# A change to a kernel

A Trainium2 kernel in raw Bass. Each change is traced through the code before it is run; then its result is given, and at the end why.

## The inputs

From the reference program:

~~~python
kernel_name = 'mk_adaln_d1_jaxref_r4_21b4d1'
~~~

The reference program's inputs, by name, type and shape:

~~~text
L0_attn_x: float32 [1, 4096, 512]
L0_attn_w_qkv: float32 [512, 1536]
L0_attn_w_out: float32 [512, 512]
L0_attn_ln_scale: float32 [32]
L0_attn_ln_bias: float32 [32]
L0_ffn_w_gate: float32 [512, 2048]
L0_ffn_w_up: float32 [512, 2048]
L0_ffn_w_down: float32 [2048, 512]
L0_c: float32 [1, 512]
L0_wmod: float32 [512, 3072]
~~~

## The kernel

This version passes the check below. Parts that the changes do not touch are left out, as marked.

~~~python
from contextlib import ExitStack
import numpy as np
import concourse.bass as bass
from concourse import mybir
# ... lines 5 to 13 stand in the diff
H = 16
D = E // H
INNER = 2048
KT = E // P
NB = N // P
CHUNK = 512
NCH = N // CHUNK
BPC = CHUNK // P
HPG = P // D
NG = H // HPG
EPS = 1e-5
START = 1
ROPE_BASE = 10000.0
def setup_phase(nc, keep, ins):
    with ExitStack() as ctx:
        sb = lambda name, shape, dt=F32: ctx.enter_context(nc.sbuf_tensor(name, shape, dt))
        sem = lambda name: ctx.enter_context(nc.semaphore(name))
        ident, gate_a, gate_b, cols = keep["ident"], keep["gate_a"], keep["gate_b"], keep["cols"]
        c_col = sb("c_col", [P, KT])
        silu_c = sb("silu_c", [P, KT])
        silu_wide = sb("silu_wide", [P, KT, P])
        wmod = sb("wmod", [P, KT, 6 * E])
        mod = sb("mod", [P, 6, E])
        gate_abs = sb("gate_abs", [P, 2, E])
        gate_neg = sb("gate_neg", [P, 2, E])
        gate_sign = sb("gate_sign", [P, 2, E])
        picked = sb("picked", [P, 4 * KT, P])
        mod_ps = [ctx.enter_context(nc.psum_tensor(f"mod_ps{s}", [P, E], F32)) for s in range(6)]
# ... lines 42 to 54 left out
        def _(sp):
            sp.dma_start(c_col[:, :], ins["c"].rearrange("o (k p) -> p (o k)", p=P), allow_slow_non_contiguous=True).then_inc(c_loaded, 16)
            for s in range(6):
                sp.dma_start(wmod[:, :, s * E:(s + 1) * E], wmod_v[:, :, s * E:(s + 1) * E]).then_inc(wmod_loaded[s], 16)
            for h in range(HPG):
                sp.dma_start(keep["qk_scale"][h * D:(h + 1) * D, :], ins["ln_scale"].unsqueeze(1)).then_inc(cols_loaded, 16)
                sp.dma_start(keep["qk_bias"][h * D:(h + 1) * D, :], ins["ln_bias"].unsqueeze(1)).then_inc(cols_loaded, 16)
# ... lines 62 to 80 left out
        def _(pe):
            pe.wait_ge(wide_done, 1)
            for s in range(6):
                pe.wait_ge(wmod_loaded[s], 16)
                for k in range(KT):
                    mm = pe.matmul(mod_ps[s][:, :], silu_wide[:, k, :], wmod[:, k, s * E:(s + 1) * E],
# ... lines 87 to 89 left out
        def _(dve):
# ... lines 91 to 98 left out
            steps = 0
# ... lines 100 to 110 left out
def projection_phase(nc, keep, ins, qk_scr, v_scr):
    with ExitStack() as ctx:
        sb = lambda name, shape, dt=F32: ctx.enter_context(nc.sbuf_tensor(name, shape, dt))
        pb = lambda name, shape: ctx.enter_context(nc.psum_tensor(name, shape, F32))
        sem = lambda name: ctx.enter_context(nc.semaphore(name))
        ident, cols, eps = keep["ident"], keep["cols"], keep["eps"]
# ... lines 117 to 120 left out
        x_in = [sb(f"x_in{i}", [P, E]) for i in range(2)]
# ... lines 122 to 126 left out
        xn = [sb(f"xn{i}", [P, E]) for i in range(2)]
        hT = [sb(f"hT{i}", [P, KT, P]) for i in range(2)]
# ... lines 129 to 148 left out
        x_loaded = [sem(f"x_loaded{i}") for i in range(2)]
# ... lines 150 to 154 left out
        xn_ready = sem("xn_ready")
        xT_ready = sem("xT_ready")
        hT_ready = sem("hT_ready")
# ... lines 158 to 170 left out
        turned = sem("turned")
# ... lines 172 to 177 left out
        x_v = ins["x"].rearrange("o (t p) e -> (o t) p e", p=P)
# ... lines 179 to 184 left out
        def steps(eng, step):
# ... lines 186 to 192 left out
        def wait(eng, s, value):
            if not isinstance(value, int) or value > 0:
                eng.wait_ge(s, value)
        def dmas(t, par):
            return (t - par) * 8
# ... lines 198 to 226 left out
        def _(pe):
            def step(s, par):
                if live(s + 1):
# ... lines 230 to 232 left out
                    for k in range(KT):
                        mm = pe.transpose(xT_ps[:, k, :], xn[1 - par][:, k * P:(k + 1) * P], ident[:, :])
                    mm.then_inc(xT_ready, 1)
                if live(s - 3):
# ... lines 237 to 239 left out
                    for c in range(QK // P):
                        mm = pe.transpose(qkT_ps[:, c * P:(c + 1) * P], qkn[:, c * HPG:(c + 1) * HPG, :], ident[:, :])
                    mm.then_inc(turned, 1)
                if live(s):
# ... lines 244 to 247 left out
                    for c in range(2):
                        for k in range(KT):
                            mm = pe.matmul(qk_ps[par][:, c * H:(c + 1) * H, :], hT[par][:, k, :],
# ... lines 251 to 253 left out
                    for k in range(KT):
                        mm = pe.matmul(v_ps[:, :], hT[par][:, k, :], wqkv[:, k, 2 * E:3 * E],
# ... lines 256 to 330 left out
        def _(act):
            def step(s, par):
                odd = 1 - par
                if live(s - 2):
# ... lines 335 to 337 left out
                    act.activation(csq[:, :, :], cent[par][:, :, :], ACT.Square).then_inc(csq_ready, 1)
                if live(s - 3):
                    t = s - 3
                    wait(act, turned, t + 1)
                    wait(act, round_ready, t)
                    wait(act, rest_ready, t)
                    act.activation(qkT[:, :], qkT_ps[:, :], ACT.Identity, bias=keep["qk_bias"][:, :],
                                   scale=keep["qk_scale"][:, :]).then_inc(qkT_ready, 1)
                if live(s - 1):
                    t = s - 1
                    wait(act, v_summed, t + 1)
                    wait(act, v_stored[odd], dmas(t, odd))
                    act.activation(v_out[odd][:, :], v_ps[:, :], ACT.Copy).then_inc(v_ready, 1)
                if live(s - 2):
                    t = s - 2
                    wait(act, hvar_ready, t + 1)
                    act.activation(hstd[:, :], hvar[:, :], ACT.Sqrt, bias=eps[:, :], scale=1.0 / D).then_inc(hstd_ready, 1)
                if live(s + 2):
                    t = s + 2
                    wait(act, xstat_done, t * 2 + 2)
                    act.activation(x_std[:, :], x_mv[:, 1:2], ACT.Sqrt, bias=eps[:, :]).then_inc(xstd_done, 1)
            steps(act, step)
        @block.gpsimd
        def _(pool):
            def step(s, par):
                odd = 1 - par
                if live(s - 1):
# ... lines 365 to 368 left out
                    pool.tensor_tensor(rot[:, :, :], rot_cos[:, :, :], rot_sin[:, :, :], ALU.add).then_inc(rot_ready, 1)
                if live(s - 3):
                    t = s - 3
                    wait(pool, round_ready, t + 1)
                    wait(pool, rest_stored[odd], dmas(t, odd))
                    pool.tensor_tensor(qk_rest[odd][:, :, :].rearrange("p c n -> p (c n)"), qkT[:, :],
                                       qk_round[odd][:, :, :].rearrange("p c n -> p (c n)").bitcast(F32),
                                       ALU.subtract).then_inc(rest_ready, 1)
                if live(s - 1):
                    t = s - 1
                    wait(pool, hmean_ready, t + 1)
                    wait(pool, qkn_ready, t - 1)
                    wait(pool, csq_ready, t - 1)
# ... lines 382 to 388 stand in the diff
        QBUF, SQBUF, POWBUF, LAG = 4, 3, 5, 3
        PAIR = 2
        HALVES = HPG // PAIR
        k_stack = sb("k_stack", [P, HPG, N], F32R)
        v_grp = sb("v_grp", [P, NB, P])
        q_stack = [sb(f"q_stack{i}", [P, HPG, CHUNK], F32R) for i in range(QBUF)]
        squares = [sb(f"squares{i}", [P, PAIR, CHUNK]) for i in range(SQBUF)]
        powers = [sb(f"powers{i}", [P, PAIR, CHUNK]) for i in range(POWBUF)]
# ... lines 397 to 402 stand in the diff
        k_loaded = [sem(f"k_loaded{c}") for c in range(NCH)]
        q_loaded = [sem(f"q_loaded{i}") for i in range(QBUF)]
        kv_free = sem("kv_free")
        q_free = sem("q_free")
# ... lines 407 to 409 left out
        masked_ready = sem("masked_ready")
        select_open = sem("select_open")
        powers_ready = sem("powers_ready")
        powers_used = sem("powers_used")
# ... lines 414 to 419 stand in the diff
        chunk_end = [max(u for u, x in enumerate(half_steps) if x[0] == j) for j in range(NCH)]
        last_use = {max(u for u, x in enumerate(half_steps) if x[1] == BPC * c + BPC - 1): c for c in range(NCH)}
        def first_query(u):
            j, i, _ = half_steps[u]
            return max(0, i - BPC * j) * P
        k_src = qk_scr[:, E:2 * E, :].rearrange("a (g h d) n -> a g d h n", g=NG, h=HPG)
# ... lines 426 to 431 stand in the diff
        block = ctx.enter_context(nc.Block())
        @block.sync
        def _(sp):
            with sp.Fori(0, NG) as g:
                for c in range(NCH):
                    sp.wait_ge(kv_free, g * NCH + (c + 1))
                    for a, part in enumerate(K_PARTS):
                        sp.dma_start(k_stack[a * D:(a + 1) * D, :, c * CHUNK:(c + 1) * CHUNK].bitcast(F32),
                                     k_src[part, g, :, :, c * CHUNK:(c + 1) * CHUNK]).then_inc(k_loaded[c], 16)
                    sp.dma_start(v_grp[:, c * BPC:(c + 1) * BPC, :],
                                 v_src[g, :, c * BPC:(c + 1) * BPC, :]).then_inc(k_loaded[c], 16)
                    sp.wait_ge(ones_ready, 1)
                    sp.wait_ge(q_free, g * NCH + (c + 1))
# ... lines 445 to 450 stand in the diff
            pe.sem_inc(kv_free, NCH)
            pe.sem_inc(q_free, QBUF)
            pe.wait_ge(ones_ready, 1)
            def scores(g, u):
                j, i, half = half_steps[u]
                n0 = first_query(u)
                if i == 0 and half == 0:
                    pe.wait_ge(q_loaded[j % QBUF], (g * (NCH // QBUF) + (j // QBUF + 1)) * (16 * len(Q_PARTS)))
                if i == BPC * j and half == 0:
                    pe.wait_ge(k_loaded[j], (g + 1) * (16 * KV_DMAS))
                pe.wait_ge(squares_ready, g * U + max(u - 1, 0) + START)
                for h in range(PAIR):
                    hh = half * PAIR + h
                    mm = pe.matmul(score_ps[u % 2][:, h, n0:], k_stack[:, hh, i * P:(i + 1) * P],
                                   q_stack[j % QBUF][:, hh, n0:], start=True, stop=True)
                mm.then_inc(scores_ready, 1)
            def weigh(g, st):
                j, i, _ = half_steps[HALVES * st]
                n0 = first_query(HALVES * st)
                first, last = i == 0, i == BPC * (j + 1) - 1
                if first:
                    pe.wait_ge(att_ready, g * NCH + max(j - 1, 0) + START)
                for half in range(HALVES):
                    u = HALVES * st + half
                    pe.wait_ge(powers_ready, g * U + (u + 1) + START)
                    for h in range(PAIR):
                        hh = half * PAIR + h
                        mm = pe.matmul(num_ps[j % 2][hh * D:(hh + 1) * D, n0:], v_grp[:, i, hh * D:(hh + 1) * D],
                                       powers[u % POWBUF][:, h, n0:], start=first, stop=last)
                if HALVES * st + 1 in last_use:
                    mm.then_inc(kv_free, 1)
                for half in range(HALVES):
                    u = HALVES * st + half
                    for h in range(PAIR):
                        hh = half * PAIR + h
                        mm = pe.matmul(den_ps[j % 2][hh * D:(hh + 1) * D, n0:], ones[:, :],
                                       powers[u % POWBUF][:, h, n0:], start=first, stop=last)
                        if h == 0 and u in chunk_end:
                            mm.then_inc(q_free, 1)
                    mm.then_inc(powers_used, 1)
            with pe.Fori(0, NG) as g:
# ... lines 492 to 498 left out
        def _(act):
            act.sem_inc(squares_ready, START)
            with act.Fori(0, NG) as g:
                for u in range(U):
                    n0 = first_query(u)
                    act.wait_ge(scores_ready, g * U + (u + 1))
                    act.wait_ge(powers_ready, g * U + max(u - SQBUF + 1, 0) + START)
                    act.activation(squares[u % SQBUF][:, :, n0:], score_ps[u % 2][:, :, n0:], ACT.Square).then_inc(squares_ready, 1)
        @block.gpsimd
        def _(pool):
            with pool.Fori(0, NG) as g:
                for n, u in enumerate(diagonals):
                    n0 = first_query(u)
                    pool.wait_ge(squares_ready, g * U + (u + 1) + START)
                    pool.sem_inc(select_open, 1)
                    corner = squares[u % SQBUF][:, :, n0:n0 + P]
                    pool.affine_select(out=corner, in_=corner, compare_op=ALU.is_ge, fill=0.0, base=0,
                                       pattern=[[0, PAIR], [1, P]], channel_multiplier=-1).then_inc(masked_ready, 1)
                    if u in chunk_end:
# ... lines 518 to 523 stand in the diff
        def _(dve):
            dve.sem_inc(powers_ready, START)
            dve.sem_inc(att_ready, START)
            dve.memset(ones[:, :], 1.0).then_inc(ones_ready, 1)
            def normalise(g, j):
                dve.wait_ge(powers_used, g * U + (chunk_end[j] + 1) + START)
                dve.reciprocal(inv_den[:, :], den_ps[j % 2][:, :]).then_inc(inverse_ready, 1)
                dve.wait_ge(inverse_ready, g * NCH + (j + 1))
                if j >= 2:
                    dve.wait_ge(att_stored[j % 2], (g * (NCH // 2) + j // 2) * 16)
                dve.tensor_tensor(att[j % 2][:, :], num_ps[j % 2][:, :], inv_den[:, :], ALU.mult).then_inc(att_ready, 1)
            with dve.Fori(0, NG) as g:
                for u in range(U):
                    j, i, half = half_steps[u]
                    n0 = first_query(u)
                    if u in diagonals:
                        dve.wait_ge(masked_ready, g * len(diagonals) + (diagonals.index(u) + 1))
                    else:
                        dve.wait_ge(squares_ready, g * U + (u + 1) + START)
                    dve.wait_ge(powers_used, g * U + max(u - POWBUF + 1, 0) + START)
                    sq = squares[u % SQBUF][:, :, n0:]
# ... lines 545 to 592 stand in the diff
        norm_open = sem("norm_open")
        std_ready = sem("std_ready")
# ... lines 595 to 600 stand in the diff
        hid_ready = sem("hid_ready")
        size_ready = sem("size_ready")
# ... lines 603 to 783 stand in the diff
    att_scr = nc.dram_tensor("att_scr", [E, N], F32).ap()
    with ExitStack() as ctx:
        sb = lambda name, shape: ctx.enter_context(nc.sbuf_tensor(name, shape, F32))
        keep = {
            "ident": sb("ident", [P, P]),
            "gate_a": sb("gate_a", [P, E]),
            "gate_b": sb("gate_b", [P, E]),
            "cols": sb("cols", [P, 4, KT]),
# ... lines 792 to 801 stand in the diff
    "ln_bias": "L0_attn_ln_bias", "w_gate": "L0_ffn_w_gate", "w_up": "L0_ffn_w_up", "w_down": "L0_ffn_w_down",
    "c": "L0_c", "wmod": "L0_wmod",
}
def rope_table():
    inv_freq = np.float32(1.0) / np.power(np.float32(ROPE_BASE), np.arange(0, D, 2, dtype=np.float32) / np.float32(D))
# ... lines 807 to 810 left out
def kernel(**inputs):
# ... lines 812 to 816 left out
    ins = {name[3:]: nc.dram_tensor(name, a.shape, mybir.dt.from_np(a.dtype), kind="ExternalInput").ap()
           for name, a in arrays.items()}
    out = nc.dram_tensor("out", (1, N, E), F32, kind="ExternalOutput").ap()
    adaln_kernel(nc, ins, out)
    r = _run(nc, [arrays], core_ids=[0])
    return r.results[0]["out"]
~~~

## The check

Each version is built for the chip and then run in the instruction-level simulator with its race detector on. The run must end, and the outputs must be finite and agree with the reference within bounds. A version can fail by a data race, a semaphore race, a deadlock, NaN or inf, wrong values, a read of memory that it has not written, or a refusal by the build. The simulator fills memory that was never written with NaN and refuses most reads of bytes that still belong to an earlier tile.

## Change 1, to the kernel above

~~~diff
--- before.py
+++ after.py
@@ -5,9 +5,12 @@
 F32 = mybir.dt.float32
 F32R = mybir.dt.float32r
 BF16 = mybir.dt.bfloat16
+F16 = mybir.dt.float16
+I32 = mybir.dt.int32
 ALU = mybir.AluOpType
 ACT = mybir.ActivationFunctionType
 AX = mybir.AxisListType
+RMAX = bass.bass_isa.ReduceOp.max
 P = 128
 N = 4096
 E = 512
@@ -382,7 +385,7 @@
                     pool.tensor_tensor(cent[odd][:, :, :], rot[:, :, :],
                                        hmean[:, :].unsqueeze(2).broadcast_to([P, QKH, D]), ALU.subtract).then_inc(cent_ready, 1)
             steps(pool, step)
-def attention_phase(nc, keep, qk_scr, v_scr, att_scr):
+def attention_phase(nc, keep, ins, qk_scr, v_scr, att_scr):
     with ExitStack() as ctx:
         sb = lambda name, shape, dt=F32: ctx.enter_context(nc.sbuf_tensor(name, shape, dt))
         sem = lambda name: ctx.enter_context(nc.semaphore(name))
@@ -397,6 +400,9 @@
         ones = sb("ones", [P, D])
         inv_den = sb("inv_den", [P, CHUNK])
         att = [sb(f"att{i}", [P, CHUNK]) for i in range(2)]
+        weights = [sb(f"weights{t}", [P, KT, E]) for t in range(3)]
+        quarter_max = sb("quarter_max", [P, 3, NG])
+        own_max = sb("own_max", [P, 6])
         score_ps = [ctx.enter_context(nc.psum_tensor(f"score_ps{i}", [P, PAIR, CHUNK], F32)) for i in range(2)]
         num_ps = [ctx.enter_context(nc.psum_tensor(f"num_ps{i}", [P, CHUNK], F32)) for i in range(2)]
         den_ps = [ctx.enter_context(nc.psum_tensor(f"den_ps{i}", [P, CHUNK], F32)) for i in range(2)]
@@ -414,6 +420,10 @@
         inverse_ready = sem("inverse_ready")
         att_ready = sem("att_ready")
         att_stored = [sem(f"att_stored{i}") for i in range(2)]
+        weights_loaded = [sem(f"weights_loaded{t}") for t in range(3)]
+        surveyed = sem("surveyed")
+        own_ready = sem("own_ready")
+        sizes_ready = sem("sizes_ready")
         half_steps = [(j, i, half) for j in range(NCH) for i in range(BPC * (j + 1)) for half in range(HALVES)]
         U = len(half_steps)
         diagonals = [u for u, (j, i, half) in enumerate(half_steps) if i >= BPC * j]
@@ -426,6 +436,9 @@
         q_src = qk_scr[:, 0:E, :].rearrange("a (g h d) n -> a g d h n", g=NG, h=HPG)
         v_src = v_scr.rearrange("(t p) (g e) -> g p t e", p=P, g=NG)
         att_dst = att_scr.rearrange("(g p) n -> g p n", g=NG)
+        quarters = [ins[w].rearrange("(k p) (g n) -> g p k n", p=P, g=NG) for w in ("w_gate", "w_up")]
+        quarters.append(ins["w_down"].rearrange("(g k p) n -> g p k n", p=P, g=NG))
+        SURVEY_AT = (120, 160, 200)
         Q_PARTS = (0, 0, 1, 1)
         K_PARTS = (0, 1, 0, 1)
         KV_DMAS = len(K_PARTS) + 1
@@ -445,6 +458,8 @@
                     for a, part in enumerate(Q_PARTS):
                         sp.dma_start(q_stack[c % QBUF][a * D:(a + 1) * D, :, :].bitcast(F32),
                                      q_src[part, g, :, :, c * CHUNK:(c + 1) * CHUNK]).then_inc(q_loaded[c % QBUF], 16)
+                for t in range(3):
+                    sp.dma_start(weights[t][:, :, :], quarters[t][g]).then_inc(weights_loaded[t], 16)
         @block.tensor
         def _(pe):
             pe.sem_inc(powers_used, START)
@@ -518,6 +533,8 @@
                         j = half_steps[u][0]
                         pool.wait_ge(att_ready, g * NCH + (j + 1) + START)
                         pool.dma_start(att_dst[g, :, j * CHUNK:(j + 1) * CHUNK], att[j % 2][:, :]).then_inc(att_stored[j % 2], 16)
+            pool.wait_ge(own_ready, 6)
+            pool.partition_all_reduce(keep["sizes"][:, :], own_max[:, :], channels=P, reduce_op=RMAX).then_inc(sizes_ready, 1)
             for i in range(2):
                 pool.wait_ge(att_stored[i], NG * NCH // 2 * 16)
         @block.vector
@@ -545,48 +562,75 @@
                     dve.tensor_tensor(powers[u % POWBUF][:, :, n0:], sq, sq, ALU.mult).then_inc(powers_ready, 1)
                     if u - LAG - 1 in chunk_end:
                         normalise(g, half_steps[u - LAG - 1][0])
+                    if u in SURVEY_AT:
+                        t = SURVEY_AT.index(u)
+                        dve.wait_ge(weights_loaded[t], (g + 1) * 16)
+                        dve.tensor_reduce(quarter_max[:, t, bass.ts(g, 1)], weights[t][:, :, :], axis=AX.XY, op=ALU.max,
+                                          apply_absolute_value=True).then_inc(surveyed, 1)
                 normalise(g, NCH - 1)
                 for i in range(2):
                     dve.wait_ge(att_stored[i], (g + 1) * (NCH // 2 * 16))
+            dve.wait_ge(surveyed, 3 * NG)
+            for t in range(3):
+                dve.tensor_reduce(own_max[:, t:t + 1], quarter_max[:, t, :], axis=AX.X, op=ALU.max).then_inc(own_ready, 1)
+            for t, src in ((3, keep["cols"][:, 3, :]), (4, keep["cols"][:, 2, :]), (5, keep["gate_b"][:, :])):
+                dve.tensor_reduce(own_max[:, t:t + 1], src, axis=AX.X, op=ALU.max, apply_absolute_value=True).then_inc(own_ready, 1)
 def mlp_phase(nc, keep, ins, att_scr, out):
     with ExitStack() as ctx:
         sb = lambda name, shape, dt=F32: ctx.enter_context(nc.sbuf_tensor(name, shape, dt))
         sem = lambda name: ctx.enter_context(nc.semaphore(name))
-        ident, cols, eps = keep["ident"], keep["cols"], keep["eps"]
+        ident, cols, eps, sizes = keep["ident"], keep["cols"], keep["eps"], keep["sizes"]
         PL = 4
         IC = INNER // (PL * P)
         KI = INNER // P
+        PARTS = 2
+        PRODUCTS = ((0, 0), (0, 1), (1, 0))
+        PPC = IC * PL
+        TINY = 2.0 ** -30
+        EXPONENT = 0x7F800000
         w_out = sb("w_out", [P, KT, E])
-        w_gate = sb("w_gate", [P, KT, INNER])
-        w_up = sb("w_up", [P, KT, INNER])
-        w_down = sb("w_down", [P, KI, E])
-        att = sb("att_in", [P, NG, CHUNK])
-        x_in = sb("xr_in", [P, BPC, E])
-        x_mid = sb("x_mid", [P, BPC, E])
+        w_gate = sb("w_gate", [P, PARTS, KT, IC, PL, P], F16)
+        w_up = sb("w_up", [P, PARTS, KT, IC, PL, P], F16)
+        w_down = sb("w_down", [P, PARTS, KI, E], F16)
+        staged = [sb(f"staged{i}", [P, KT, PL * P]) for i in range(2)]
+        feed = sb("feed", [P, NG * CHUNK])
+        att = feed[:, :].rearrange("p (g n) -> p g n", g=NG)
+        xn = feed[:, :].rearrange("p (b e) -> p b e", b=BPC)
+        x_mid = [sb(f"x_mid{i}", [P, BPC, E]) for i in range(2)]
         stats = sb("stats", [P, BPC, 6])
         mv = sb("mv", [P, BPC, 2])
         std = sb("std", [P, BPC])
         rstd = sb("rstd", [P, BPC])
-        xn = sb("xn_mid", [P, BPC, E])
-        hT = sb("hT_mid", [P, KT, CHUNK])
+        turned = sb("turned", [P, CHUNK])
+        hT = [sb(f"hT_mid{i}", [P, PARTS, KT, CHUNK], F16) for i in range(2)]
         silu = [sb(f"silu{i}", [P, CHUNK]) for i in range(2)]
         hid = sb("hid", [P, PL, CHUNK])
         size = sb("size", [P, PL, CHUNK])
         above1 = sb("above1", [P, 3, CHUNK], BF16)
         above2 = sb("above2", [P, 2, CHUNK], BF16)
         above3 = sb("above3", [P, CHUNK], BF16)
-        part = sb("part", [P, PL, CHUNK], BF16)
         score = sb("score", [P, PL, CHUNK], BF16)
-        kept = [sb(f"kept{i}", [P, PL, CHUNK]) for i in range(2)]
+        kept = sb("kept", [P, PARTS, PL, CHUNK], F16)
+        bound = sb("bound", [P, 4])
+        power = sb("power", [P, 4])
+        inverse = sb("inverse", [P, 4])
+        scale = sb("scale", [P, 4])
+        root = sb("root", [P, 2])
+        kept_scale = sb("kept_scale", [P, 1])
+        unscale = sb("unscale", [P, 3])
+        shift_b = sb("shift_b", [P, KT])
+        scale_b = sb("scale_b", [P, KT])
         ring = [ctx.enter_context(nc.psum_tensor(f"ring{i}", [P, E], F32)) for i in range(4)]
         y_ps = [ctx.enter_context(nc.psum_tensor(f"y_ps{i}", [P, E], F32)) for i in range(BPC)]
         w_out_loaded = sem("w_out_loaded")
-        w_in_loaded = sem("w_in_loaded")
-        w_down_loaded = sem("w_down_loaded")
         w_out_gated = sem("w_out_gated")
-        w_down_gated = sem("w_down_gated")
+        staged_loaded = [sem(f"staged_loaded{i}") for i in range(2)]
+        down_gated = sem("down_gated")
+        w_high = sem("w_high")
+        w_rest = sem("w_rest")
+        scale_step = sem("scale_step")
         att_loaded = sem("att_loaded")
-        x_loaded = sem("xr_loaded")
+        x_loaded = [sem(f"xr_loaded{i}") for i in range(2)]
         projected = sem("projected")
         mid_ready = sem("mid_ready")
         stat_step = sem("stat_step")
@@ -595,6 +639,8 @@
         rstd_ready = sem("rstd_ready")
         xn_ready = sem("xnm_ready")
         xT_ready = sem("xTm_ready")
+        turned_ready = sem("turned_ready")
+        high_ready = sem("high_ready")
         hT_ready = sem("hTm_ready")
         pair_ready = sem("pair_ready")
         silu_ready = sem("silu_ready")
@@ -603,181 +649,322 @@
         above_ready = sem("above_ready")
         part_ready = sem("part_ready")
         score_ready = sem("score_ready")
+        select_ready = sem("select_ready")
+        kept_high = sem("kept_high")
         kept_ready = sem("kept_ready")
-        kept_used = sem("kept_used")
+        down_done = sem("down_done")
         y_ready = sem("y_ready")
         out_ready = sem("out_ready")
-        out_stored = sem("out_stored")
+        out_stored = [sem(f"out_stored{i}") for i in range(2)]
         x_v = ins["x"].rearrange("o (c b p) e -> (o c) p b e", p=P, b=BPC)
         out_v = out.rearrange("o (c b p) e -> (o c) p b e", p=P, b=BPC)
         att_v = att_scr.rearrange("(g p) (c n) -> c p g n", p=P, n=CHUNK)
+        gate_v = ins["w_gate"].rearrange("(k p) (i n) -> i p k n", p=P, i=IC)
+        up_v = ins["w_up"].rearrange("(k p) (i n) -> i p k n", p=P, i=IC)
         down_v = ins["w_down"].rearrange("(i p a) e -> i p a e", p=P, a=PL)
-        gate_v = w_gate[:, :, :].rearrange("p k (i c a) -> p k i a c", c=P, a=PL)
-        up_v = w_up[:, :, :].rearrange("p k (i c a) -> p k i a c", c=P, a=PL)
+        STAGES = [("gate", 0), ("up", 0)]
+        for i in range(IC):
+            STAGES += ([("gate", i + 1), ("up", i + 1)] if i + 1 < IC else []) + [("down", i)]
+        SRC = {"gate": gate_v, "up": up_v, "down": down_v}
+        def staged_at(kind, i):
+            return STAGES.index((kind, i))
+        def chunks(eng, chunk):
+            chunk(0, 0)
+            with eng.Fori(0, (NCH - 2) // 2) as i:
+                for b in range(2):
+                    chunk(i * 2 + (1 + b), 1 - b)
+            chunk(NCH - 1, (NCH - 1) % 2)
+        def last(c):
+            return isinstance(c, int) and c == NCH - 1
+        def wait(eng, s, value):
+            if not isinstance(value, int) or value > 0:
+                eng.wait_ge(s, value)
+        def dmas(c, par):
+            return (c - par) * 8
         block = ctx.enter_context(nc.Block())
         @block.sync
         def _(sp):
+            def load(c, par):
+                wait(sp, out_stored[par], dmas(c, par))
+                sp.dma_start(x_mid[par][:, :, :], x_v[c]).then_inc(x_loaded[par], 16)
+                wait(sp, xT_ready, c * KT)
+                sp.dma_start(att, att_v[c]).then_inc(att_loaded, 16)
             sp.dma_start(w_out[:, :, :], ins["w_out"].rearrange("(k p) e -> p k e", p=P)).then_inc(w_out_loaded, 16)
-            with sp.Fori(0, NCH) as c:
-                sp.wait_ge(projected, c * BPC + START)
-                sp.dma_start(att[:, :, :], att_v[c]).then_inc(att_loaded, 16)
-                sp.wait_ge(mid_ready, c * BPC + START)
-                sp.dma_start(x_in[:, :, :], x_v[c]).then_inc(x_loaded, 16)
+            load(0, 0)
+            def chunk(c, par):
+                if not (isinstance(c, int) and c == 0):
+                    wait(sp, out_ready, c * BPC)
+                    sp.dma_start(out_v[c - 1], x_mid[1 - par][:, :, :]).then_inc(out_stored[1 - par], 16)
+                if not last(c):
+                    load(c + 1, 1 - par)
+            chunks(sp, chunk)
+            sp.wait_ge(out_ready, NCH * BPC)
+            sp.dma_start(out_v[NCH - 1], x_mid[(NCH - 1) % 2][:, :, :]).then_inc(out_stored[(NCH - 1) % 2], 16)
+            for par in range(2):
+                sp.wait_ge(out_stored[par], NCH // 2 * 16)
         @block.gpsimd
         def _(pool):
-            for k in range(KT):
-                pool.dma_start(w_gate[:, k, :], ins["w_gate"][k * P:(k + 1) * P, :]).then_inc(w_in_loaded, 16)
-                pool.dma_start(w_up[:, k, :], ins["w_up"][k * P:(k + 1) * P, :]).then_inc(w_in_loaded, 16)
-            for i in range(IC):
-                pool.dma_start(w_down[:, i * PL:(i + 1) * PL, :], down_v[i]).then_inc(w_down_loaded, 16)
-            with pool.Fori(0, NCH) as c:
-                pool.wait_ge(out_ready, c * BPC + BPC + START)
-                pool.dma_start(out_v[c], x_mid[:, :, :]).then_inc(out_stored, 16)
-            pool.wait_ge(out_stored, NCH * 16)
+            for n, (kind, i) in enumerate(STAGES):
+                if n >= 2:
+                    pool.wait_ge(w_high, n - 1)
+                    pool.wait_ge(w_rest, n - 1)
+                pool.dma_start(staged[n % 2][:, :, :], SRC[kind][i]).then_inc(staged_loaded[n % 2], 16)
         @block.tensor
         def _(pe):
-            for counted in (projected, kept_used, y_ready):
-                pe.sem_inc(counted, START)
-            pe.wait_ge(w_out_gated, 1)
             def project(c):
-                pe.wait_ge(att_loaded, (c + 1) * 16)
+                wait(pe, att_loaded, (c + 1) * 16)
                 for b in range(BPC):
-                    if b == 0:
-                        pe.wait_ge(hid_ready, c * (IC * PL) + START)
+                    if b % 2 == 0:
+                        wait(pe, hid_ready, (c - 1) * PPC + (2 * PL + 1 + b // 2))
                     for k in range(NG):
                         mm = pe.matmul(ring[b][:, :], att[:, k, b * P:(b + 1) * P], w_out[:, k, :],
                                        start=(k == 0), stop=(k == NG - 1))
                     mm.then_inc(projected, 1)
             def turn(c):
+                wait(pe, xn_ready, c * BPC + BPC)
                 for k in range(KT):
-                    pe.wait_ge(xn_ready, c * BPC + BPC)
+                    if k % 2 == 0:
+                        wait(pe, hid_ready, (c - 1) * PPC + (3 * PL + 1 + k // 2))
                     for b in range(BPC):
                         mm = pe.transpose(ring[k][:, b * P:(b + 1) * P], xn[:, b, k * P:(k + 1) * P], ident[:, :])
                     mm.then_inc(xT_ready, 1)
-            def gate_up(c, i):
-                for a in range(PL):
-                    n = i * PL + a
-                    pe.wait_ge(hid_ready, c * (IC * PL) + max(n - 1, 0) + START)
-                    if n < 2:
-                        pe.wait_ge(hT_ready, (c + 1) * KT)
-                    for w, bank in ((gate_v, ring[2 * (n % 2)]), (up_v, ring[2 * (n % 2) + 1])):
-                        for k in range(KT):
-                            mm = pe.matmul(bank[:, :], w[:, k, i, a, :], hT[:, k, :], start=(k == 0), stop=(k == KT - 1))
-                    mm.then_inc(pair_ready, 1)
+            def gate_up(c, par, n):
+                i, a = n // PL, n % PL
+                if isinstance(c, int) and c == 0 and a == 0:
+                    pe.wait_ge(w_rest, staged_at("up", i) + 1)
+                    pe.wait_ge(w_high, staged_at("up", i) + 1)
+                if n < 2:
+                    wait(pe, hT_ready, (c + 1) * KT)
+                elif n in (2 * PL + 2, 2 * PL + 3) and not last(c):
+                    wait(pe, mid_ready, (c + 1) * BPC + 2 * (n - 2 * PL - 1))
+                elif n in (3 * PL + 2, 3 * PL + 3) and not last(c):
+                    wait(pe, turned_ready, (c + 1) * KT + 2 * (n - 3 * PL - 1))
+                else:
+                    wait(pe, hid_ready, c * PPC + (n - 1))
+                for w, bank in ((w_gate, ring[2 * (n % 2)]), (w_up, ring[2 * (n % 2) + 1])):
+                    for k in range(KT):
+                        for m, (wp, hp) in enumerate(PRODUCTS):
+                            mm = pe.matmul(bank[:, :], w[:, wp, k, i, a, :], hT[par][:, hp, k, :],
+                                           start=(k == 0 and m == 0), stop=(k == KT - 1 and m == 2))
+                mm.then_inc(pair_ready, 1)
             def down(c, i):
-                pe.wait_ge(kept_ready, c * IC + (i + 1) + START)
+                if isinstance(c, int) and c == 0:
+                    pe.wait_ge(w_rest, staged_at("down", i) + 1)
+                    pe.wait_ge(w_high, staged_at("down", i) + 1)
+                wait(pe, kept_ready, c * IC + (i + 1))
                 if i == 0:
-                    pe.wait_ge(out_ready, c * BPC + START)
+                    wait(pe, out_ready, c * BPC)
                 for b in range(BPC):
                     for a in range(PL):
-                        mm = pe.matmul(y_ps[b][:, :], kept[i % 2][:, a, b * P:(b + 1) * P], w_down[:, i * PL + a, :],
-                                       start=(i == 0 and a == 0), stop=(i == IC - 1 and a == PL - 1))
-                    if i == IC - 1:
+                        for m, (kp, wp) in enumerate(PRODUCTS):
+                            mm = pe.matmul(y_ps[b][:, :], kept[:, kp, a, b * P:(b + 1) * P],
+                                           w_down[:, wp, i * PL + a, :], start=(i == 0 and a == 0 and m == 0),
+                                           stop=(i == IC - 1 and a == PL - 1 and m == 2))
+                    if b < BPC - 1:
+                        if i == IC - 1:
+                            mm.then_inc(y_ready, 1)
+                    elif i < IC - 1:
+                        mm.then_inc(down_done, 1)
+                    else:
                         mm.then_inc(y_ready, 1)
-                    elif b == BPC - 1:
-                        mm.then_inc(kept_used, 1)
-            with pe.Fori(0, NCH) as c:
-                project(c)
-                turn(c)
-                pe.wait_ge(w_in_loaded, 2 * KT * 16)
-                pe.wait_ge(w_down_gated, KI)
-                gate_up(c, 0)
-                for i in range(1, IC):
-                    gate_up(c, i)
-                    down(c, i - 1)
-                down(c, IC - 1)
+            pe.wait_ge(w_out_gated, 1)
+            project(0)
+            turn(0)
+            def chunk(c, par):
+                for i in range(IC):
+                    gate_up(c, par, i * PL)
+                    gate_up(c, par, i * PL + 1)
+                    if i > 0:
+                        down(c, i - 1)
+                    elif not (isinstance(c, int) and c == 0):
+                        down(c - 1, IC - 1)
+                    if i == 2 and not last(c):
+                        project(c + 1)
+                    if i == 3 and not last(c):
+                        turn(c + 1)
+                    gate_up(c, par, i * PL + 2)
+                    gate_up(c, par, i * PL + 3)
+            chunks(pe, chunk)
+            down(NCH - 1, IC - 1)
         @block.scalar
         def _(act):
-            with act.Fori(0, NCH) as c:
-                act.wait_ge(stat_step, c * (2 * BPC) + 2 * BPC)
+            def high(n):
+                kind, i = STAGES[n]
+                if kind == "down":
+                    act.wait_ge(down_gated, i + 1)
+                    act.activation(w_down[:, 0, i * PL:(i + 1) * PL, :], staged[n % 2][:, :, :], ACT.Copy).then_inc(w_high, 1)
+                    return
+                act.wait_ge(staged_loaded[n % 2], (n // 2 + 1) * 16)
+                act.wait_ge(scale_step, SCALE_STEPS)
+                w, which = (w_gate, 0) if kind == "gate" else (w_up, 1)
+                for k in range(KT):
+                    op = act.activation(w[:, 0, k, i, :, :], staged[n % 2][:, k, :].rearrange("p (c a) -> p a c", a=PL),
+                                        ACT.Identity, bias=0.0, scale=scale[:, which:which + 1])
+                op.then_inc(w_high, 1)
+            def deviation(c):
+                wait(act, stat_step, c * (2 * BPC) + 2 * BPC)
                 act.activation(std[:, :], mv[:, :, 1], ACT.Sqrt, bias=eps[:, :]).then_inc(std_ready, 1)
+            def absolute(c, m):
+                wait(act, hid_ready, c * PPC + (m + 1))
+                if m % PL == 0:
+                    wait(act, above_ready, (c * IC + m // PL) * 3)
+                act.activation(size[:, m % PL, :], hid[:, m % PL, :], ACT.Abs).then_inc(size_ready, 1)
+            SCALE_STEPS = 13
+            deviation(0)
+            high(0)
+            high(1)
+            def chunk(c, par):
                 for i in range(IC):
                     for a in range(PL):
                         n = i * PL + a
-                        act.wait_ge(pair_ready, c * (IC * PL) + (n + 1))
-                        act.wait_ge(hid_ready, c * (IC * PL) + max(n - 1, 0) + START)
-                        act.activation(silu[n % 2][:, :], ring[2 * (n % 2)][:, :], ACT.Silu).then_inc(silu_ready, 1)
-                        if n > 0:
-                            m = n - 1
-                            act.wait_ge(hid_ready, c * (IC * PL) + (m + 1) + START)
-                            if m % PL == 0:
-                                act.wait_ge(above_ready, (c * IC + m // PL) * 3 + START)
-                            act.activation(size[:, m % PL, :], hid[:, m % PL, :], ACT.Abs).then_inc(size_ready, 1)
-                m = IC * PL - 1
-                act.wait_ge(hid_ready, (c + 1) * (IC * PL) + START)
-                act.activation(size[:, m % PL, :], hid[:, m % PL, :], ACT.Abs).then_inc(size_ready, 1)
+                        if a == 2 and i == 2 and not last(c):
+                            deviation(c + 1)
+                        if a == 2 and isinstance(c, int) and c == 0:
+                            for kind, ii in ([("gate", i + 1), ("up", i + 1)] if i + 1 < IC else []) + [("down", i)]:
+                                high(staged_at(kind, ii))
+                        wait(act, pair_ready, c * PPC + (n + 1))
+                        wait(act, hid_ready, c * PPC + (n - 1))
+                        act.activation(silu[n % 2][:, :], ring[2 * (n % 2)][:, :], ACT.Silu,
+                                       scale=unscale[:, 0:1]).then_inc(silu_ready, 1)
+                        if a > 0:
+                            absolute(c, n - 1)
+                    absolute(c, i * PL + PL - 1)
+            chunks(act, chunk)
         @block.vector
         def _(dve):
-            for counted in (mid_ready, hid_ready, above_ready, kept_ready, out_ready):
-                dve.sem_inc(counted, START)
+            steps = [0]
+            def chained(op):
+                steps[0] += 1
+                op.then_inc(scale_step, 1)
+                dve.wait_ge(scale_step, steps[0])
             dve.wait_ge(w_out_loaded, 16)
             for k in range(KT):
                 op = dve.tensor_tensor(w_out[:, k, :], w_out[:, k, :], keep["gate_a"][:, :], ALU.mult)
             op.then_inc(w_out_gated, 1)
-            dve.wait_ge(w_down_loaded, IC * 16)
-            for k in range(KI):
-                dve.tensor_tensor(w_down[:, k, :], w_down[:, k, :], keep["gate_b"][:, :], ALU.mult).then_inc(w_down_gated, 1)
-            def norm(c):
-                dve.wait_ge(x_loaded, (c + 1) * 16)
+            ROOT_E = float(E) ** 0.5
+            chained(dve.tensor_copy(bound[:, 0:2], sizes[:, 0:2]))
+            chained(dve.tensor_tensor(bound[:, 2:3], sizes[:, 2:3], sizes[:, 5:6], ALU.mult))
+            chained(dve.tensor_tensor(bound[:, 3:4], sizes[:, 3:4], sizes[:, 4:5], ALU.add))
+            chained(dve.tensor_scalar(bound[:, 3:4], bound[:, 3:4], ROOT_E * 1.01, None, ALU.mult))
+            chained(dve.tensor_scalar(bound[:, :], bound[:, :], TINY, None, ALU.max))
+            chained(dve.tensor_scalar(power[:, :].bitcast(I32), bound[:, :].bitcast(I32), EXPONENT, None, ALU.bitwise_and))
+            chained(dve.reciprocal(inverse[:, :], power[:, :]))
+            chained(dve.tensor_scalar(scale[:, 0:4], inverse[:, 0:4], 2.0 ** 13, None, ALU.mult))
+            chained(dve.tensor_scalar(root[:, :], inverse[:, 0:2], inverse[:, 3:4], 2.0, ALU.mult, ALU.mult))
+            chained(dve.tensor_tensor(kept_scale[:, :], root[:, 0:1], root[:, 1:2], ALU.mult))
+            chained(dve.reciprocal(unscale[:, 2:3], kept_scale[:, :]))
+            chained(dve.tensor_scalar(unscale[:, 0:2], power[:, 0:2], power[:, 3:4], 2.0 ** -26, ALU.mult, ALU.mult))
+            chained(dve.tensor_scalar(unscale[:, 2:3], unscale[:, 2:3], power[:, 2:3], 2.0 ** -13, ALU.mult, ALU.mult))
+            dve.tensor_scalar(unscale[:, 1:2], unscale[:, 1:2], kept_scale[:, :], None, ALU.mult).then_inc(scale_step, 1)
+            dve.tensor_scalar(shift_b[:, :], cols[:, 2, :], scale[:, 3:4], None, ALU.mult).then_inc(scale_step, 1)
+            dve.tensor_scalar(scale_b[:, :], cols[:, 3, :], scale[:, 3:4], None, ALU.mult).then_inc(scale_step, 1)
+            steps[0] += 3
+            def rest(n):
+                kind, i = STAGES[n]
+                dve.wait_ge(staged_loaded[n % 2], (n // 2 + 1) * 16)
+                if kind == "down":
+                    for a in range(PL):
+                        op = dve.scalar_tensor_tensor(out=staged[n % 2][:, a, :], in0=staged[n % 2][:, a, :], scalar=scale[:, 2:3],
+                                                      in1=keep["gate_b"][:, :], op0=ALU.mult, op1=ALU.mult)
+                    op.then_inc(down_gated, 1)
+                    dve.wait_ge(w_high, n + 1)
+                    dve.tensor_tensor(w_down[:, 1, i * PL:(i + 1) * PL, :], staged[n % 2][:, :, :],
+                                      w_down[:, 0, i * PL:(i + 1) * PL, :], ALU.subtract).then_inc(w_rest, 1)
+                    return
+                w, which = (w_gate, 0) if kind == "gate" else (w_up, 1)
+                dve.wait_ge(w_high, n + 1)
+                for k in range(KT):
+                    op = dve.scalar_tensor_tensor(out=w[:, 1, k, i, :, :], in0=staged[n % 2][:, k, :].rearrange("p (c a) -> p a c", a=PL),
+                                                  scalar=scale[:, which:which + 1], in1=w[:, 0, k, i, :, :],
+                                                  op0=ALU.mult, op1=ALU.subtract)
+                op.then_inc(w_rest, 1)
+            def norm(c, par):
+                wait(dve, x_loaded[par], dmas(c, par) + 16)
                 for b in range(BPC):
-                    dve.wait_ge(projected, c * BPC + (b + 1) + START)
-                    dve.tensor_tensor(x_mid[:, b, :], ring[b][:, :], x_in[:, b, :], ALU.add).then_inc(mid_ready, 1)
-                    dve.wait_ge(mid_ready, c * BPC + (b + 1) + START)
-                    dve.bn_stats(stats[:, b, :], x_mid[:, b, :]).then_inc(stat_step, 1)
-                dve.wait_ge(stat_step, c * (2 * BPC) + BPC)
+                    wait(dve, projected, c * BPC + (b + 1))
+                    dve.tensor_tensor(x_mid[par][:, b, :], ring[b][:, :], x_mid[par][:, b, :], ALU.add).then_inc(mid_ready, 1)
+                    wait(dve, mid_ready, c * BPC + (b + 1))
+                    dve.bn_stats(stats[:, b, :], x_mid[par][:, b, :]).then_inc(stat_step, 1)
+                wait(dve, stat_step, c * (2 * BPC) + BPC)
                 dve.sem_inc(norm_open, 1)
                 for b in range(BPC):
                     dve.bn_aggr(mv[:, b, :], stats[:, b, :]).then_inc(stat_step, 1)
-                dve.wait_ge(std_ready, c + 1)
+                wait(dve, std_ready, c + 1)
                 dve.reciprocal(rstd[:, :], std[:, :]).then_inc(rstd_ready, 1)
-                dve.wait_ge(rstd_ready, c + 1)
+                wait(dve, rstd_ready, c + 1)
                 for b in range(BPC):
-                    dve.tensor_scalar(xn[:, b, :], x_mid[:, b, :], mv[:, b, 0:1], rstd[:, b:b + 1],
+                    dve.tensor_scalar(xn[:, b, :], x_mid[par][:, b, :], mv[:, b, 0:1], rstd[:, b:b + 1],
                                       ALU.subtract, ALU.mult).then_inc(xn_ready, 1)
+            def modulate(c, par):
                 for k in range(KT):
-                    dve.wait_ge(xT_ready, c * KT + (k + 1))
-                    dve.tensor_scalar(hT[:, k, :], ring[k][:, :], cols[:, 3, k:k + 1], cols[:, 2, k:k + 1],
-                                      ALU.mult, ALU.add).then_inc(hT_ready, 1)
-            def hidden(c, i):
-                dve.wait_ge(kept_ready, c * IC + i + START)
-                for a in range(PL):
-                    n = i * PL + a
-                    dve.wait_ge(silu_ready, c * (IC * PL) + (n + 1))
-                    dve.tensor_tensor(hid[:, a, :], ring[2 * (n % 2) + 1][:, :], silu[n % 2][:, :], ALU.mult).then_inc(hid_ready, 1)
+                    wait(dve, xT_ready, c * KT + (k + 1))
+                    wait(dve, hT_ready, c * KT + k)
+                    dve.tensor_scalar(turned[:, :], ring[k][:, :], scale_b[:, k:k + 1], shift_b[:, k:k + 1],
+                                      ALU.mult, ALU.add).then_inc(turned_ready, 1)
+                    wait(dve, turned_ready, c * KT + (k + 1))
+                    dve.tensor_copy(hT[par][:, 0, k, :], turned[:, :]).then_inc(high_ready, 1)
+                    wait(dve, high_ready, c * KT + (k + 1))
+                    dve.tensor_tensor(hT[par][:, 1, k, :], turned[:, :], hT[par][:, 0, k, :], ALU.subtract).then_inc(hT_ready, 1)
+            def hidden(c, n):
+                if n % PL == 0:
+                    wait(dve, kept_ready, c * IC + n // PL)
+                wait(dve, silu_ready, c * PPC + (n + 1))
+                dve.scalar_tensor_tensor(out=hid[:, n % PL, :], in0=ring[2 * (n % 2) + 1][:, :], scalar=unscale[:, 1:2],
+                                         in1=silu[n % 2][:, :], op0=ALU.mult, op1=ALU.mult).then_inc(hid_ready, 1)
             def sparsify(c, i):
                 s = c * IC + i
-                dve.wait_ge(size_ready, s * PL + PL)
+                wait(dve, size_ready, s * PL + PL)
                 dve.tensor_tensor(above1[:, :, :], size[:, 0:3, :], size[:, 1:4, :], ALU.is_ge).then_inc(above_ready, 1)
                 dve.tensor_tensor(above2[:, :, :], size[:, 0:2, :], size[:, 2:4, :], ALU.is_ge).then_inc(above_ready, 1)
                 dve.tensor_tensor(above3[:, :], size[:, 0, :], size[:, 3, :], ALU.is_ge).then_inc(above_ready, 1)
-                dve.wait_ge(above_ready, s * 3 + 3 + START)
-                dve.tensor_tensor(part[:, 0, :], above1[:, 0, :], above2[:, 0, :], ALU.add).then_inc(part_ready, 1)
-                dve.tensor_tensor(part[:, 1, :], above1[:, 1, :], above2[:, 1, :], ALU.add).then_inc(part_ready, 1)
-                dve.tensor_tensor(part[:, 2, :], above1[:, 2, :], above2[:, 0, :], ALU.subtract).then_inc(part_ready, 1)
-                dve.tensor_tensor(part[:, 3, :], above1[:, 2, :], above2[:, 1, :], ALU.add).then_inc(part_ready, 1)
-                dve.wait_ge(part_ready, s * 4 + 4)
-                dve.tensor_tensor(score[:, 0, :], part[:, 0, :], above3[:, :], ALU.add).then_inc(score_ready, 1)
-                dve.tensor_tensor(score[:, 1, :], part[:, 1, :], above1[:, 0, :], ALU.subtract).then_inc(score_ready, 1)
-                dve.tensor_tensor(score[:, 2, :], part[:, 2, :], above1[:, 1, :], ALU.subtract).then_inc(score_ready, 1)
-                dve.tensor_tensor(score[:, 3, :], part[:, 3, :], above3[:, :], ALU.add).then_inc(score_ready, 1)
-                dve.wait_ge(score_ready, s * 4 + 4)
-                if i >= 2:
-                    dve.wait_ge(kept_used, c * (IC - 1) + (i - 1) + START)
+                wait(dve, above_ready, s * 3 + 3)
+                dve.tensor_tensor(score[:, 0:2, :], above1[:, 0:2, :], above2[:, 0:2, :], ALU.add).then_inc(part_ready, 1)
+                dve.tensor_tensor(score[:, 2, :], above1[:, 2, :], above2[:, 0, :], ALU.subtract).then_inc(part_ready, 1)
+                dve.tensor_tensor(score[:, 3, :], above1[:, 2, :], above2[:, 1, :], ALU.add).then_inc(part_ready, 1)
+                wait(dve, part_ready, s * 3 + 3)
+                dve.tensor_tensor(score[:, 0, :], score[:, 0, :], above3[:, :], ALU.add).then_inc(score_ready, 1)
+                dve.tensor_tensor(score[:, 1:3, :], score[:, 1:3, :], above1[:, 0:2, :], ALU.subtract).then_inc(score_ready, 1)
+                dve.tensor_tensor(score[:, 3, :], score[:, 3, :], above3[:, :], ALU.add).then_inc(score_ready, 1)
+                wait(dve, score_ready, s * 3 + 3)
+                for a, (test, least) in enumerate(((ALU.is_ge, 2.0), (ALU.is_ge, 1.0), (ALU.is_ge, 0.0), (ALU.is_le, 1.0))):
+                    dve.scalar_tensor_tensor(out=hid[:, a, :], in0=score[:, a, :], scalar=least,
+                                             in1=hid[:, a, :], op0=test, op1=ALU.mult).then_inc(select_ready, 1)
+                wait(dve, select_ready, s * PL + PL)
+                if i > 0:
+                    wait(dve, down_done, c * (IC - 1) + i)
                 else:
-                    dve.wait_ge(y_ready, c * BPC + START)
-                for a, (test, bound) in enumerate(((ALU.is_ge, 2.0), (ALU.is_ge, 1.0), (ALU.is_ge, 0.0), (ALU.is_le, 1.0))):
-                    op = dve.scalar_tensor_tensor(out=kept[i % 2][:, a, :], in0=score[:, a, :], scalar=bound,
-                                                  in1=hid[:, a, :], op0=test, op1=ALU.mult)
-                op.then_inc(kept_ready, 1)
-            with dve.Fori(0, NCH) as c:
-                norm(c)
+                    wait(dve, y_ready, c * BPC)
+                dve.tensor_copy(kept[:, 0, :, :], hid[:, :, :]).then_inc(kept_high, 1)
+                wait(dve, kept_high, s + 1)
+                dve.tensor_tensor(kept[:, 1, :, :], hid[:, :, :], kept[:, 0, :, :], ALU.subtract).then_inc(kept_ready, 1)
+            def add(c, par):
+                for b in range(BPC):
+                    wait(dve, y_ready, c * BPC + (b + 1))
+                    dve.scalar_tensor_tensor(out=x_mid[par][:, b, :], in0=y_ps[b][:, :], scalar=unscale[:, 2:3],
+                                             in1=x_mid[par][:, b, :], op0=ALU.mult, op1=ALU.add).then_inc(out_ready, 1)
+            norm(0, 0)
+            rest(0)
+            dve.wait_ge(scale_step, steps[0])
+            modulate(0, 0)
+            rest(1)
+            def chunk(c, par):
                 for i in range(IC):
-                    hidden(c, i)
+                    hidden(c, i * PL)
+                    hidden(c, i * PL + 1)
+                    if isinstance(c, int) and c == 0:
+                        for kind, ii in ([("gate", i + 1), ("up", i + 1)] if i + 1 < IC else []) + [("down", i)]:
+                            rest(staged_at(kind, ii))
+                    elif i == 0:
+                        add(c - 1, 1 - par)
+                    if i == 2 and not last(c):
+                        norm(c + 1, 1 - par)
+                    if i == 3 and not last(c):
+                        modulate(c + 1, 1 - par)
+                    hidden(c, i * PL + 2)
+                    hidden(c, i * PL + 3)
                     sparsify(c, i)
-                for b in range(BPC):
-                    dve.wait_ge(y_ready, c * BPC + (b + 1) + START)
-                    dve.tensor_tensor(x_mid[:, b, :], x_mid[:, b, :], y_ps[b][:, :], ALU.add).then_inc(out_ready, 1)
-                dve.wait_ge(out_stored, (c + 1) * 16)
+            chunks(dve, chunk)
+            add(NCH - 1, (NCH - 1) % 2)
 def adaln_kernel(nc, ins, out):
     qk_scr = nc.dram_tensor("qk_scr", [2, 2 * E, N], F32).ap()
     v_scr = nc.dram_tensor("v_scr", [N, E], F32).ap()
@@ -792,10 +979,11 @@
             "qk_scale": sb("qk_scale", [P, 1]),
             "qk_bias": sb("qk_bias", [P, 1]),
             "eps": sb("eps", [P, 1]),
+            "sizes": sb("sizes", [P, 6]),
         }
         setup_phase(nc, keep, ins)
         projection_phase(nc, keep, ins, qk_scr, v_scr)
-        attention_phase(nc, keep, qk_scr, v_scr, att_scr)
+        attention_phase(nc, keep, ins, qk_scr, v_scr, att_scr)
         mlp_phase(nc, keep, ins, att_scr, out)
 _INS = {
     "x": "L0_attn_x", "w_qkv": "L0_attn_w_qkv", "w_out": "L0_attn_w_out", "ln_scale": "L0_attn_ln_scale",
~~~

### Trace

1. The hunks, in order.
 - Header: adds `F16`, `I32`, `RMAX`.
 - Attention: takes `ins`; adds `weights[0..2]`, `quarter_max`, `own_max`, and semaphores `weights_loaded`, `surveyed`, `own_ready`, `sizes_ready`. SP gets three loads per group, DVE three surveys per group and six final reduces, Pool one all-reduce into `keep["sizes"]`.
 - MLP memory: weights become fp16 high/rest pairs; adds `staged`, shared `feed` (att and xn), two `x_mid`, two `hT`, single `kept`, and scale columns. PSUM stays `ring` 4 + `y_ps` 4.
 - MLP flow: chunk c+1's `project` and `turn` move inside chunk c; `down(c-1, 3)` moves into chunk c; stores go to SP; the `gate_up` waits are rewritten; START is dropped.
 - `keep` gains `sizes`.

2. Does MLP SBUF fit? In bytes per partition: `w_out` 8192; three weights 98304; `staged` 16384; `feed` 8192; `x_mid` 16384; `turned` 2048; `hT` 16384; `silu` 4096; `hid`+`size` 16384; masks 6144; `score` 4096; `kept` 8192. That is 204800. Small tiles: stats, mv, std, rstd 160; bound, power, inverse, scale 64; root 8, kept_scale 4, unscale 12, shift/scale_b 32: 280. `keep`: 512+2048+2048+64+12+24 = 4708. The total is 209788, against about 212992 usable (the Trainium skill's SBUF page gives 224 KiB less 16 KiB). It fits by about 3,000 bytes. PSUM is 8 banks of 8.

3. Can SP overwrite `weights[t]` of group g before the survey reads it? SP reaches group g+1's weight loads after `sp.wait_ge(kv_free, ...)` for c=7, value (g+1)*8+8. With the initial 8, that needs all eight frees of group g. Their u lie in j=7, at 224+2*(4c+3)+1, so at least 231, and `weigh` waits on `powers_ready` for them. Those DVE ops follow the surveys at 120, 160 and 200. Closed.

4. Can DVE at u=120 stall for ever on `weights_loaded`? SP at c=7 needs `q_free` 8g+8, which is 4 initial plus the frees through j=3 of the group (u=79). Powers up to 119 are already issued and `normalise` for j=1 ran at about u=29, so PE can supply those frees. No cycle appears. The PE loop body at lines 492-498 is left out.

5. Scales: `chained` is called 13 times, equal to `SCALE_STEPS`; three more make 16, which DVE awaits before `modulate(0, 0)`. Powers of two put weights and h below 2^14. By norms, |gate| < 4·√512·pg·ph, so hid times 4/(pg·pu·ph²) is below 32768, under the fp16 limit. `unscale` undoes 2^26, `kept_scale` and 2^13. Scores: `score[:, 1:3] -= above1[:, 0:2]` reproduces the former four sums. The arithmetic agrees.

6. `feed`: xn writes follow four `projected` waits, so att has been read. `load(c+1)` waits `xT_ready` (c+1)*4, so xn has been read. `x_mid[1-par]` is reloaded after `out_stored[1-par]` reaches `dmas`; for c+1=2, par 0, that is 16. Ordered.

7. `kept` single buffer: for i>0 `down_done` c*3+i covers `down(c, i-1)`; for i=0 `y_ready` c*4 covers `down(c-1, 3)`. `y_ps` rewrite waits `out_ready` c*4. `size` waits `above_ready`. `hid` rewrite waits `kept_ready`. All closed.

8. Staging: stages are gate0, up0, gate1, up1, down0, gate2, up2, down1, gate3, up3, down2, down3. Pool waits `w_high` and `w_rest` at n-1 before refilling slot n%2. ACT and DVE walk the same order in chunk 0, and `down_gated` comes before `w_high` for down. No cycle.

9. `ring` inside a chunk. `gate_up` n uses banks 2(n%2) and 2(n%2)+1.
 - `project(c+1)` comes after n=9: b=0 waits `hid_ready` 16c+9 (n=8 consumed), b=2 waits 16c+10. Good.
 - n=10 and 11 wait `mid_ready` 4(c+1)+2 and +4, the adds that read rings 0,1 and 2,3. Good.
 - `turn(c+1)` waits 16c+13 and 16c+14; n=14 and 15 wait `turned_ready` +2 and +4. Good.

10. `ring` across the chunk edge. Who orders the n=14 readers of chunk c-1 before n=0 of chunk c? The old code always had `pe.wait_ge(hid_ready, c * (IC * PL) + max(n - 1, 0) + START)`. The new n<2 branch has only `wait(pe, hT_ready, (c + 1) * KT)`. Take c=1: PE waits `hT_ready` 8. DVE chunk 0 at i=3 runs hidden 12, hidden 13, rest, `modulate(1, 1)`, then hidden 14 and 15. So `hT_ready` reaches 8 before DVE even issues hidden 14, which reads `ring[1]`.

11. Does another wait close it? PE's stream is `turn(1)`, gate_up 14 (waits `turned_ready` 6), gate_up 15 (waits 8), gate_up(1, 0). None depends on silu 14 or hidden 14. `down(0, 3)`, whose `kept_ready` 4 would cover them, comes only after gate_up(1, 0) and gate_up(1, 1). The c==0 weight waits do not apply. Thus PE writes `ring[0]` and `ring[1]` with `start=True` unordered against ACT's Silu read of `ring[0]` and DVE's read of `ring[1]`. The n=1 matmuls have the same gap against n=15 on `ring[2]` and `ring[3]`. In time n=15 is issued just before, so its Silu cannot even start until its matmuls end, while PE goes straight on to n=0 and then n=1. The Trainium skill's PSUM page says a PE write and a reader in one bank are not arbitrated and must be guarded by semaphore.

12. First chunk: `project(0)`, `turn(0)` and gate_up(0, 0) are ordered, since `hT_ready` 4 comes after every ring read. The gap is absent at c=0 and opens at c=1, for every later chunk.

13. Remaining: the all-reduce input waits `own_ready` 6. `sizes_ready` is awaited by no printed line, so `sizes` relies on the end of the block; what that drains is not printed. This is a lesser doubt.

14. Weighing: space, scales, staging and intra-chunk ring use hold. The missing order at the chunk edge exists on every schedule, even if the timing of n=0 often hides an actual overlap. The forecast is a data race on the `ring` banks between PE writes for n=0 or 1 of chunk 1 and the ACT/DVE reads for n=14 or 15 of chunk 0.

Verdict before the run: it fails with a data race (chance of passing: 8 in 100).

### Result

The version deadlocked.

~~~text
DeadlockException: Deadlock detected!
simulate(): machine quiescent with 45 timeline(s) still parked — deadlock:
  core 0 I-11091: parked on SemWait { wait: SyncWait { sync_type: semaphore, id: 194, ant_name: Some("stat_step"), wait_mode: sem_ge_imm, wait_value: Some(16), wait_reg: None }, receive_overhead_ns: 8 }
  core 0 I-11735: parked on SemWait { wait: SyncWait { sync_type: semaphore, id: 186, ant_name: Some("w_high"), wait_mode: sem_ge_imm, wait_value: Some(9), wait_reg: None }, receive_overhead_ns: 7 }
  core 0 I-12717: parked on SemWait { wait: SyncWait { sync_type: semaphore, id: 215, ant_name: Some("out_ready"), wait_mode: sem_ge_reg, wait_value: None, wait_reg: Some("SP_tmp_8245") }, receive_overhead_ns: 0 }
  core 0 I-8330: parked on SemWait { wait: SyncWait { sync_type: semaphore, id: 186, ant_name: Some("w_high"), wait_mode: sem_ge_imm, wait_value: Some(9), wait_reg: None }, receive_overhead_ns: 8 }
  core 0 I-8750: parked on SemWait { wait: SyncWait { sync_type: semaphore, id: 193, ant_name: Some("mid_ready"), wait_mode: sem_ge_imm, wait_value: Some(6), wait_reg: None }, receive_overhead_ns: 29 }
[cut]
~~~

## Trying a fix

Chunk 0 has a cycle of waits at i=2. ACT calls `deviation(1)` before its `high` calls and parks on `stat_step` 16, that is 1*8+8. Those counts come from `norm(1, 1)`, which DVE reaches only after `rest(8)`. That call waits for `w_high` 9, which `high(8)`, behind `deviation(1)` on ACT, would supply. Pool's refill for stage 10 awaits the same count; PE awaits `mid_ready` 6 in n=10, also from `norm`; SP awaits `out_ready`. The message is cut. The change put `deviation` ahead of `high`. ACT needs DVE's order: weights, then norm. Moving `norm` instead would disturb DVE. Separately, the chunk-edge `ring` gap of steps 10 and 11 is real and hidden by the deadlock, so n<2 also needs a `hid_ready` wait.

~~~diff
--- before.py
+++ after.py
@@ -736,4 +736,5 @@
                 if n < 2:
                     wait(pe, hT_ready, (c + 1) * KT)
+                    wait(pe, hid_ready, c * PPC + (n - 1))
                 elif n in (2 * PL + 2, 2 * PL + 3) and not last(c):
                     wait(pe, mid_ready, (c + 1) * BPC + 2 * (n - 2 * PL - 1))
@@ -818,9 +819,9 @@
                     for a in range(PL):
                         n = i * PL + a
-                        if a == 2 and i == 2 and not last(c):
-                            deviation(c + 1)
                         if a == 2 and isinstance(c, int) and c == 0:
                             for kind, ii in ([("gate", i + 1), ("up", i + 1)] if i + 1 < IC else []) + [("down", i)]:
                                 high(staged_at(kind, ii))
+                        if a == 2 and i == 2 and not last(c):
+                            deviation(c + 1)
                         wait(act, pair_ready, c * PPC + (n + 1))
                         wait(act, hid_ready, c * PPC + (n - 1))
~~~

ACT now supplies `w_high` 9 to 11 before it awaits `norm(1, 1)`, in DVE's order. The added wait asks for 16c-1 at n=0 and 16c at n=1, so hidden 14 or 15 has read its banks, and through `silu_ready` ACT's read is covered. At c=0 both values are at most 0 and are skipped. PE issued those products earlier, so no new cycle appears. The unawaited `sizes_ready` and fp16 accuracy remain risks. Chance of passing: 82 in 100.

The patched version passed the check.

The pass confirms that the wait cycle is gone and that the check finds no race with both hunks in. It does not prove the `hid_ready` hunk, which no run tested alone, and the patched version was not run on a chip. The patch cures the fault and gives up nothing that could run: in chunk 0 `deviation(1)` could never finish ahead of the three `high` calls, and in later chunks ACT makes no `high` calls, so its order there is unchanged. `sizes_ready`, which no printed line awaits, still rests on the end of the block.

## Why change 1 failed

The rule is in the code: each engine runs its queue in order, so two engines stop when each waits for an increment that stands behind the other's wait. Before the change neither queue could do so: DVE gated the weights without ACT, and ACT's square root was its first work in each chunk.

The second fault, at the chunk edge, has its own rule: PE may rewrite a bank that other engines read in the same quadrants only after a wait or a barrier that covers those last readers. `hT_ready` counts increments that DVE makes before hidden 14 and 15, so it covers neither. The old `hid_ready` wait at every n did.

A chip would hang on the cycle too: the Trainium skill's page on debugging hangs lists unsatisfiable semaphore waits as a cause.

The trace in hindsight. Step 8 went wrong. It said "ACT and DVE walk the same order in chunk 0" and "No cycle", comparing only the order of stages. It left out the other waits between the two engines, the one in `deviation` and the increments of `norm`. Writing both queues for `i == 2` side by side would have shown the crossed waits. Step 14 repeats the error when it counts staging among the things that hold, and so its verdict names the data race and not the deadlock that comes first.

Steps 10 and 11 hold by the code: n = 0 and 1 of chunk 1 lack an order against hidden 14 and 15. The failing run stopped in chunk 0, so no run showed that race. The patched version waits for `hid_ready` 15 and 16 there, and lacks the gap.

Step 4's "about u=29" should be u = 27: `chunk_end` 23 plus `LAG` 3 plus 1. Its conclusion stands.

To carry over. When one-time staging work is interleaved with a look-ahead for the next chunk on two engines that wait on each other, write both queues out for the iteration where the two meet and check that each engine's awaited increment is not behind its own wait. Matching the staging order alone is not enough.
